# A change to a kernel

A Trainium2 kernel in raw Bass. Each change is traced through the code before it is run; then its result is given, and at the end why.

## The inputs

The reference program's inputs, by name, type and shape:

~~~text
x: float32 [4096, 128]
adj: float32 [4096, 4096]
L0_gnn_kernel: float32 [128, 128]
L0_gnn_bias: float32 [128]
L0_gnn_beta: float32 [4096]
L1_gnn_H_v: float32 [128, 1]
L2_gnn_W: float32 [128, 256]
L2_gnn_b: float32 [128]
L3_gnn_Wq: float32 [128, 128]
L3_gnn_bq: float32 [128]
L3_gnn_Wk: float32 [128, 128]
L3_gnn_bk: float32 [128]
L3_gnn_Wv: float32 [128, 128]
L3_gnn_bv: float32 [128]
L3_gnn_Ws: float32 [128, 128]
L3_gnn_bs: float32 [128]
L3_gnn_Wb: float32 [384, 1]
~~~

## The kernel

This version passes the check below. Parts that the changes do not touch are left out, as marked.

~~~python
from contextlib import ExitStack
import numpy as np
import concourse.bass as bass
from concourse import mybir
F32 = mybir.dt.float32
BF16 = mybir.dt.bfloat16
F16 = mybir.dt.float16
I32 = mybir.dt.int32
ALU = mybir.AluOpType
ACT = mybir.ActivationFunctionType
AX = mybir.AxisListType
P = 128
N = 4096
T = N // P
LEAD = 4
SPREAD = T - LEAD
NB = 8
BW = N // NB
TB = BW // P
# ... lines 20 to 23 left out
C = P // H
NC = N // P
# ... lines 26 to 32 stand in the diff
NBUF2 = 4
STEPS = -(-QUADS // TURN)
BEHIND = TURN + NBUF - 2
FLAT = QUADS + TURN + NBUF
ZERO_ROW = NB * P * T * TB
DB = 3
DT = DB * TB
FIXED = (T - DT) // NBUF2 - 1
PLAIN = T // NBUF - 1
EARLY = 4 * MQ
EACH = (DB * T - EARLY) // (FIXED * NBUF2)
# ... lines 44 to 50 stand in the diff
LOW = 0.1 * NEG
LAST_GROUPS = (0, 2 * TB, 4 * TB, T)
SCALE = float(np.float32(1.0) / np.float32(np.sqrt(C)))
def build(nc, x, adj_rows, k0, b0, beta, hv, w2, b2, wq, bq, wkvs, bkvs, wb, out, h1_table, h2_table, kv_table,
          adj_table, mask_table):
    ctx = ExitStack()
    with ctx:
        def sb(name, shape, dt=F32):
            return ctx.enter_context(nc.sbuf_tensor(name, shape, dt))
        def sem(name):
            return ctx.enter_context(nc.semaphore(name))
        x_sb = sb("x_sb", [P, T, P])
# ... lines 63 to 70 left out
        zeros = sb("zeros", [P, P])
# ... lines 72 to 94 left out
        iota_c = iota_s[:, 0:NC, :]
        iota_r = sb("iota_r", [P, T], F16)
# ... lines 97 to 102 stand in the diff
        pad_node = sb("pad_node", [P, 1])
        pad_row = sb("pad_row", [P, 1])
        from_node = sb("from_node", [P, 1])
        seen = sb("seen", [P, 2, TB, T])
# ... lines 107 to 115 stand in the diff
        chunk = sb("chunk", [P, TB, T], F16)
        present = sb("present", [P, 2, TB, NC])
        more = sb("more", [P, TB, NP])
# ... lines 119 to 122 left out
        bounds = sb("bounds", [P, T + 1], I32)
        step_at = sb("step_at", [P, STEPS])
        step_at2 = sb("step_at2", [P, MOST2])
        steps = sb("steps", [P, 2])
# ... lines 127 to 131 left out
        qval = sb("qval", [P, 3, 3])
# ... lines 133 to 141 stand in the diff
        selfterm = work[:, 16384:20480].rearrange("p (t f) -> p t f", t=T)
# ... lines 143 to 148 left out
        ag = work[:, 29568:30592].rearrange("p (h c n) -> p h c n", h=4, c=HALF)
# ... lines 150 to 152 left out
        ac = work[:, 0:NBUF * QW].rearrange("p (b c n) -> p b c n", b=NBUF, c=QC)
        hg1 = work[:, NBUF * QW:NBUF * QC * (2 * P + 1)].rearrange("p (b c f) -> p b c f", b=NBUF, c=QC)
        hg2 = work[:, 2048:4096].rearrange("p (b c f) -> p b c f", b=NBUF2, c=QC)
        kvg = work[:, 0:NBUF * 2 * QW].rearrange("p (b c f) -> p b c f", b=NBUF, c=QC)
# ... lines 157 to 178 left out
        xr = h_sb
# ... lines 180 to 185 left out
        iotas = sem("iotas")
# ... lines 187 to 189 left out
        flag_ready = sem("flag_ready")
# ... lines 191 to 202 left out
        link_s = sem("link_s")
# ... lines 204 to 212 stand in the diff
        qv_ready = sem("qv_ready")
        qv_done = sem("qv_done")
        tables_ready = sem("tables_ready")
        row_stored = [sem(f"row_stored{b}") for b in range(TB)]
        q_out = sem("q_out")
# ... lines 218 to 223 stand in the diff
        mean_done = sem("mean_done")
# ... lines 225 to 232 left out
        pv_done = {k: sem(f"pv_done{k}") for k in (1, 2, 3)}
# ... lines 234 to 238 left out
        mk_stored = [sem(f"mk_stored{b}") for b in range(2 * NBUF)]
# ... lines 240 to 256 left out
        block = ctx.enter_context(nc.Block())
# ... lines 258 to 282 left out
        link_ln = sem("link_ln")
# ... lines 284 to 291 stand in the diff
                return
            eng.wait_ge(s, value)
        def settle(eng):
            eng.nop(nofuse=True)
        def each_tile(eng, body, n=T):
# ... lines 297 to 301 left out
        def overlapped(eng, head, tail, lead=1, n=T):
# ... lines 303 to 315 left out
        def rows_of_before(k):
            return 4 * T * (k - 2) + 16 if k > 1 else 0
# ... lines 318 to 321 left out
        class Quad:
            def __init__(self, step, u, bufs=NBUF, per=None):
                self.per = per or (TURN if bufs == NBUF else bufs)
                self.bufs, self.u, self.b, self.q = bufs, u % self.per, u % bufs, self.per * step + u
                self.step = step + u // self.per if u // self.per else step
                self.turn = self.per // bufs * step + u // bufs
            def ahead(self, n):
                return Quad(self.step, self.u + n, self.bufs, self.per)
        def further_turns(eng):
            return eng.value_load(stepsi[0:1, 0:1], min_val=1, max_val=STEPS - PLAIN)
        def each_quad(eng, body, further=None):
# ... lines 333 to 340 left out
        def sparse_quads(eng, body, beside=None, between=None):
# ... lines 342 to 348 left out
            last = eng.value_load(stepsi[0:1, 1:2], min_val=FIXED + 1, max_val=MOST2)
# ... lines 350 to 358 left out
        def loads_of_layer_1(g, turns):
            return TURN // NBUF * turns + (1 if g.b < NBUF - 1 else 0)
        USES = PLAIN // 2 + 1
        def mask_buffer(g):
            return (g.q + NBUF) % (2 * NBUF) if isinstance(g.q, int) and g.q < NBUF * PLAIN else NBUF + g.u
        def unstaged(b):
# ... lines 365 to 387 stand in the diff
            def __call__(self, ins):
                self.n += 1
                assert self.n <= self.per
                ins.then_inc(self.s, 1)
                self.dve.wait_ge(self.s, self.base + self.n)
                settle(self.dve)
            def end(self):
                assert self.n == self.per, self.n
# ... lines 396 to 403 left out
        def _(sp):
            block_rows = adj_block
            sp.dma_start(x_sb[:, 0:LEAD, :], lead_rows(x)).then_inc(x_full[0], 16)
            sp.dma_start(x_sb[:, LEAD:T // 2, :], spread_rows(x)[:, 0:T // 2 - LEAD, :]).then_inc(x_full[0], 16)
            sp.dma_start(x_sb[:, T // 2:T, :], spread_rows(x)[:, T // 2 - LEAD:SPREAD, :]).then_inc(x_full[1], 16)
            with nc.allow_non_contiguous_dma(reason="small constants"):
                sp.dma_start(beta_sb[:, 0:LEAD], beta[0:LEAD * P].rearrange("(t p) -> p t", p=P)).then_inc(beta_full, 16)
                sp.dma_start(beta_sb[:, LEAD:T], beta[LEAD * P:N].rearrange("(p t) -> p t", t=SPREAD)).then_inc(beta_full, 16)
# ... lines 412 to 423 left out
            for j, (w, b) in enumerate(zip(wkvs, bkvs)):
                sp.dma_start(wkvs_sb[:, j * P:(j + 1) * P], w).then_inc(ld, 16)
# ... lines 426 to 438 stand in the diff
                    hi = min(width, lo + P)
                    with nc.allow_non_contiguous_dma(reason="a column of zeros"):
                        sp.dma_start(table[N:N + P, lo:hi], zeros[:, 0:hi - lo]).then_inc(pads, 16)
            def store_rows(k):
                table, row, ready = {2: (h2_table, None, post_done[2]),
                                     3: (kv_table, kvrow, post_done[3])}[k]
                with sp.Fori(0, T // TB) as i:
                    for b in range(TB):
                        sp.wait_ge(ready, TB * i + b + 1)
                        rows = table[0:N, :].rearrange("(p m) f -> p m f", p=P)[:, bass.ds(TB * i + b, 1), :]
                        got = h_sb[:, TB * i + b, :] if k == 2 else row[:, b, :]
                        sp.dma_start(rows.rearrange("p m f -> p (m f)"), got).then_inc(row_stored[b], 16)
            def adj_read(eng, k, q):
                if k == 3:
                    eng.wait_ge(s_read, H * q + 1)
                else:
                    s, n = {1: (lgT_ready, 1), 2: (pv_done[2], 2)}[k]
                    eng.wait_ge(s, q + n)
            def load_adj(k):
# ... lines 458 to 464 stand in the diff
                        t = quad_value(sp, quad_tile, q, T)
# ... lines 466 to 473 stand in the diff
                    b = mask_buffer(g)
                    sp.dma_start(mask_table[bass.ds(g.q * P, P), :], mk1[:, b, :]).then_inc(mk_stored[b], 16)
                def mask_stored(g):
                    if isinstance(g.q, int):
                        if g.q == 0:
                            return
                        sp.wait_ge(mk_stored[(g.q - 1 + NBUF) % (2 * NBUF)], 16 * ((g.q - 1) // (2 * NBUF) + 1))
                    else:
                        uses = g.turn - PLAIN + USES + (1 if g.u else 0)
                        sp.wait_ge(mk_stored[NBUF + (g.u - 1) % NBUF], 16 * uses)
                    settle(sp)
                    sp.sem_inc(mk_free, 1)
                def step(g):
                    adj_read(sp, k, g.q)
                    ahead = g.ahead(bufs - 1)
                    if k != 2 and not isinstance(ahead.q, int):
                        load_index(ahead)
# ... lines 491 to 499 stand in the diff
                    mask_stored(end)
                    sp.wait_ge(mk_ready, end.q + 3)
                    for n in range(NBUF - 1):
                        sp.dma_start(mask_table[bass.ds((end.q + n) * P, P), :], mk1[:, 0, :]).then_inc(mk_all, 16)
                    sp.wait_ge(mk_all, 16 * (NBUF - 1))
# ... lines 505 to 510 stand in the diff
                sp.wait_ge(list_read, 2 * n + 4)
                settle(sp)
                first = sp.value_load(pairs[0:1, bass.ds(n, 1)], min_val=0, max_val=QUADS // 2)
                end = sp.value_load(pairs[0:1, bass.ds(n + 1, 1)], min_val=1, max_val=QUADS // 2)
# ... lines 515 to 519 left out
            last = sp.value_load(pairs[0:1, 2 * NB:2 * NB + 1], min_val=1, max_val=QUADS // 2)
            sp.wait_ge(tables_ready, 1)
            sp.wait_ge(pads, 16 * 5)
            sp.wait_ge(adj_pads, 16 * BEHIND)
            for h in range(4):
                sp.wait_ge(ag_stored[h], 16 * last + 16)
                settle(sp)
            turns1 = load_adj(1)
            sp.wait_ge(link_e[1], 1)
# ... lines 529 to 538 left out
            for i in range(GROUPS):
                sp.wait_ge(fin_ready, i + 1)
                lo = FT * i if i else LEAD
                if i == 0:
                    sp.dma_start(lead_rows(out), x_sb[:, 0:LEAD, :]).then_inc(fin_out, 16)
                sp.dma_start(spread_rows(out)[:, lo - LEAD:FT * i + FT - LEAD, :],
                             x_sb[:, lo:FT * i + FT, :]).then_inc(fin_out, 16)
            sp.wait_ge(fin_out, 16 * (GROUPS + 1))
        @block.gpsimd
        def _(pool):
            for s in primed:
                pool.sem_inc(s, 1)
# ... lines 551 to 557 stand in the diff
            nc.gpsimd.iota(step_at[:, :], [[TURN, STEPS]], 0, 0, True).then_inc(iotas, 1)
            nc.gpsimd.iota(step_at2[:, :], [[NBUF2, MOST2]], 0, 0, True).then_inc(iotas, 1)
# ... lines 560 to 566 stand in the diff
            nc.gpsimd.memset(ident[:, :], 0.0).then_inc(cst, 1)
            nc.gpsimd.memset(ones[:, :], 1.0).then_inc(cst, 1)
            nc.gpsimd.memset(zeros[:, :], 0.0).then_inc(cst, 1)
            nc.gpsimd.memset(half_neg[:, :], 0.5 * NEG).then_inc(cst, 1)
# ... lines 571 to 596 stand in the diff
                        in_offset=bass.IndirectOffsetOnAxis(ap=adj_stage[:, h // 2, at:at + 1], axis=0)).then_inc(ag_full[h], 16)
# ... lines 598 to 602 left out
            with pool.Fori(0, 2 * NB) as n:
# ... lines 604 to 606 left out
                end = pool.value_load(pairs[0:1, bass.ds(n + 1, 1)], min_val=1, max_val=QUADS // 2)
                with pool.Fori(first, end) as i:
                    gather_pair(i)
            last = pool.value_load(pairs[0:1, 2 * NB:2 * NB + 1], min_val=1, max_val=QUADS // 2)
            for h in range(4):
# ... lines 612 to 634 stand in the diff
                def step(g):
                    pool.wait_ge(pv_done[k], g.q + 2)
                    gather(g.ahead(bufs - 1))
# ... lines 638 to 642 left out
                turns = further + PLAIN
                for b in range(TB):
                    pool.wait_ge(row_stored[b], rows_of_before(k + 1))
                for b in range(bufs - 1):
                    gather(Quad(0, b, bufs))
                steps = sparse_quads(pool, step) if k == 2 else each_quad(pool, step, further)
                for b in range(bufs - 1):
# ... lines 650 to 656 stand in the diff
            gather_nodes(2)
            pool.wait_ge(link_e[2], 5)
# ... lines 659 to 662 left out
        def _(act):
            def deviations(n, tiles=slice(0, T)):
                act.wait_ge(var_ready, n + 1)
                nc.scalar.activation(lnw[:, 3, tiles], lnw[:, 2, tiles], ACT.Sqrt).then_inc(std_ready, 1)
            def normalise(k):
# ... lines 668 to 670 left out
                def relu(t, b):
# ... lines 672 to 674 left out
                    nc.scalar.activation(to, x_sb[:, t, :], ACT.Relu, bias=nmean[:, bass.ds(t, 1)],
                                         scale=rstd[:, bass.ds(t, 1)]).then_inc(ht_ready[k], 1)
# ... lines 677 to 689 left out
                def store_group(b):
                    tiles = slice(FT * b, FT * b + FT)
# ... lines 692 to 731 left out
            def see(nb, b, first=False, final=False):
# ... lines 733 to 740 left out
                act.wait_ge(flag_ready, nb + 1)
# ... lines 742 to 760 left out
            act.wait_ge(list_read, T + 2)
# ... lines 762 to 769 stand in the diff
                act.wait_ge(mx_ready[1], q + 2)
# ... lines 771 to 773 left out
                nc.scalar.activation(e1[:, g.u % 2, :], ps[:, g.u % 2, :], ACT.Exp, bias=nbest[:, b:b + 1],
                                     accum_out=part[:, b:b + 1]).then_inc(e_ready[1], 1)
            def mask1(g):
                wait(act, mk_free, g.q + 1 - NBUF if isinstance(g.q, int) and g.q < NBUF * PLAIN else g.q + 1)
                nc.scalar.activation(mk1[:, mask_buffer(g), :], ps[:, g.u % 2, :], ACT.Relu, bias=half_neg[:, 0:1],
                                     scale=-1.0).then_inc(mk_ready, 1)
            def turned1(g):
                act.wait_ge(eT_done[1], g.q + 2)
                act.wait_ge(pv_done[1], g.q + 2)
# ... lines 783 to 866 left out
        def _(dve):
# ... lines 868 to 917 left out
            def seen_of(nb):
                return seen[:, bass.ds(nb % 2, 1), :, :].rearrange("p a t m -> p (a t) m")
            def present_of(nb):
# ... lines 921 to 927 stand in the diff
                before, of_tile = (ps[:, 5, 128 * n + 128:128 * n + 256] for n in range(2))
                flat = (lambda a: a[:, :, :].rearrange("p t m -> p (t m)"))
                link(nc.vector.tensor_tensor_scan(flat(run), flat(gate), of_tile, 0.0, ALU.mult, ALU.add))
# ... lines 931 to 953 left out
            def code(nb, j):
# ... lines 955 to 957 left out
                nc.vector.tensor_tensor(coded[:, b, 1, :, :], iota_c, chunk[:, j:j + 1, :]
                                        .to_broadcast([P, NC, T]), ALU.is_equal).then_inc(link_t, 1)
# ... lines 960 to 962 left out
                nc.vector.tensor_tensor(coded[:, b, 0, :, :], coded[:, b, 1, :, :], iota_r[:, :]
                                        .rearrange("p (a m) -> p a m", a=1).to_broadcast([P, NC, T]), ALU.mult).then_inc(coded_ready, 1)
# ... lines 965 to 967 left out
            def lists(nb, j):
# ... lines 969 to 975 stand in the diff
                got, there = ps[:, 7 if j % 2 else 3, P:P + NC], present_of(nb)[:, j, :]
                nc.vector.scalar_tensor_tensor(idxf[:, 0, :], got, from_node[:, 0:1], there, ALU.add, ALU.mult)
                link(nc.vector.scalar_tensor_tensor(idxf[:, 1, :], got, row0[:, bass.ds(n, 1)], there, ALU.add, ALU.mult))
# ... lines 979 to 982 left out
            def number_quads():
# ... lines 984 to 999 left out
# ... lines 1000 to 1009 stand in the diff
                    link(nc.vector.tensor_scalar(step_at[:, :], step_at[:, :], ends[:, T:T + 1], None, ALU.is_lt))
                    nc.vector.tensor_reduce(steps[:, 0:1], step_at[:, :], AX.X, ALU.add)
                    link(nc.vector.tensor_reduce(steps[:, 1:2], below[:, :], AX.X, ALU.add))
                    link(nc.vector.tensor_scalar(steps[:, 0:1], steps[:, 0:1], -1.0 * PLAIN, None, ALU.add))
                    link.end()
                    nc.vector.tensor_copy(stepsi[:, :], steps[:, :]).then_inc(tables_ready, 1)
                    dve.wait_ge(tables_ready, 1)
                return count, tiles, firsts
            def reduce_slot(nb, q):
                dve.wait_ge(slot_full[q], 16 * nb + 16 if not isinstance(nb, int) else 16 * (nb + 1))
# ... lines 1020 to 1085 left out
            for n in range(T // TB // 2):
                t = T // 2 + TB * n
# ... lines 1088 to 1096 stand in the diff
            nc.vector.tensor_scalar(pad_node[:, :], own[:, :], float(N), None, ALU.add)
# ... lines 1098 to 1108 stand in the diff
                block0(nb, nb - 1, nb - 2)
            list_quarters(NB - 2, 3)
# ... lines 1111 to 1120 stand in the diff
            list_quarters(NB - 1, 0)
            count, tiles, firsts = number_quads()
# ... lines 1123 to 1137 left out
            best, grown, nbest, alpha, part = (sm[:, 3 + NBUF * n:3 + NBUF * n + NBUF] for n in range(5))
# ... lines 1139 to 1144 stand in the diff
                link = Link(dve, link_a, 1, q)
                link(nc.vector.tensor_scalar(neg, ac[:, b, :, :].rearrange("p c n -> p (c n)"), 0.0, NEG,
# ... lines 1147 to 1152 left out
            def maxima(g):
# ... lines 1154 to 1162 left out
                nc.vector.tensor_scalar(nbest[:, b:b + 1], best[:, b:b + 1], -1.0, None, ALU.mult).then_inc(mx_ready[1], 1)
# ... lines 1164 to 1198 left out
            nc.vector.tensor_scalar(hmean, hsum, 1.0 / N, None, ALU.mult).then_inc(post_done[1], 1)
# ... lines 1200 to 1202 left out
            nc.vector.tensor_copy(acc, hmean.rearrange("p (a f) -> p a f", a=1)
                                  .to_broadcast([P, T + 1, P])).then_inc(state_reset[1], 1)
# ... lines 1205 to 1208 left out
            end = Quad(each_quad(dve, step1), 0)
            dve.wait_ge(e_ready[1], end.q + 3)
# ... lines 1211 to 1215 left out
            def step2(g):
                q, b = g.q, g.b
                t = quad_value(dve, quad_tile, q + begin2, T)
# ... lines 1219 to 1231 stand in the diff
            for n, rows in enumerate((wkvs_sb, bkvs_bc)):
                ins = nc.vector.tensor_tensor_reduce(out=junks[:, n, :], in0=rows[:, 2 * P:3 * P], in1=wb_bc[:, P:2 * P], scale=1.0,
# ... lines 1234 to 1238 left out
            begin2 = first_sparse(dve)
            def add_block(nb):
                rows = acc[:, TB * nb:TB * nb + TB, :]
# ... lines 1242 to 1303 left out
            def maxima3(g):
# ... lines 1305 to 1308 left out
                nc.vector.tensor_scalar(nbest3[:, b, :], best3[:, b, :], -SCALE, None, ALU.mult).then_inc(mx_ready[3], 1)
                nc.vector.tensor_scalar(capped3[:, (b + 1) % NBUF, :], best3[:, b, :], cap[:, bass.ds(q + 1, 1)], None,
                                        ALU.min).then_inc(cap_ready, 1)
            def turned3(g, c):
                dve.wait_ge(eT_done[3], QC * g.q + c + 2)
                dve.wait_ge(pv_done[3], g.q + 2)
                nc.vector.tensor_copy(eT[:, c, :, :], ps[:, 6, :].rearrange("p (h n) -> p h n", h=H)).then_inc(eT_outd, 1)
            def add_up3(g):
# ... lines 1317 to 1331 left out
                dve.wait_ge(pv_read[3], q + 3)
# ... lines 1333 to 1338 stand in the diff
                    return zed3[:, FT * i:FT * i + FT]
                def outputs(i):
                    tiles = slice(FT * i, FT * i + FT)
# ... lines 1342 to 1350 left out
                    nc.vector.tensor_tensor(sums, sums, xz[:, tiles, :], ALU.add).then_inc(z_ready, 1)
# ... lines 1352 to 1356 left out
                def blend(i):
                    tiles = slice(FT * i, FT * i + FT)
                    dve.wait_ge(scaled, i + 1)
                    nc.vector.tensor_tensor(x_sb[:, tiles, :], out_of(i), x_sb[:, tiles, :], ALU.add).then_inc(fin_ready, 1)
                def blend_tiles(i):
                    dve.wait_ge(gate_ready, i + 1)
                    for j in range(FT):
                        t = FT * i + j
                        ins = nc.vector.scalar_tensor_tensor(x_sb[:, t, :], fin[:, i, j, :], zed3[:, t:t + 1], x_sb[:, t, :],
# ... lines 1366 to 1372 stand in the diff
                    blend(i - 1)
                gate_of(GROUPS - 1)
# ... lines 1375 to 1386 left out
            nc.vector.tensor_scalar(capped3[:, 0, :], best3[:, NBUF - 1, :], cap[:, 0:1], None, ALU.min).then_inc(cap_ready, 1)
            nc.vector.memset(qT[:, T * P:(T + 1) * P], 0.0).then_inc(post_done[3], 1)
# ... lines 1389 to 1395 stand in the diff
                scores(Quad(0, b))
                maxima3(Quad(0, b))
            turned3(Quad(0, 0), 1)
            end = Quad(each_quad(dve, step3, further), 0)
            dve.wait_ge(e_ready[3], H * end.q + H + 3)
            settle(dve)
            finish3()
        @block.tensor
# ... lines 1404 to 1410 stand in the diff
                    return mm(ps[:, 6, :], ones[:, :], h1_rows[:, TB * b:TB * b + TB, 0:P], start=(b == 0), stop=(b == T // TB - 1))
                def turn(t, b):
# ... lines 1413 to 1415 left out
                def multiply(t, b):
                    pe.wait_ge(hT_ready, T * (k - 2) + t + 1)
                    wait(pe, post_done[k], t - 1)
                    rows, bank = hT[:, b % 2, :], 2 + b % 2
# ... lines 1420 to 1528 left out
            def step1(g):
# ... lines 1530 to 1534 left out
                    ins = nc.tensor.transpose(ps[:, 3, c * P:(c + 1) * P], e1[:, g.u % 2, c * P:(c + 1) * P], ident[:, :])
# ... lines 1536 to 1541 stand in the diff
                ins.then_inc(pv_done[1], 1)
            logits(Quad(0, 0))
# ... lines 1544 to 1546 left out
            def neighbours(g):
# ... lines 1548 to 1553 left out
                ins.then_inc(pv_done[2], 1)
# ... lines 1555 to 1578 left out
            last = sparse_quads(pe, neighbours, dense_part, lambda: turn_block(DB - 1))
            pe.wait_ge(pv_read[2], NBUF2 * last + 2)
            project(3)
# ... lines 1582 to 1587 stand in the diff
                    ins = nc.tensor.transpose(ps[:, 0, c * P:(c + 1) * P], kvg[:, b, c, 0:P], ident[:, :])
                ins.then_inc(kT_done, 1)
            def scores(g):
# ... lines 1591 to 1594 left out
                for h in range(H):
                    rows = slice(C * h, C * h + C)
                    mm(ps[:, 1 + h, :], qs[rows, b, :], kT[rows, :], start=True, stop=True).then_inc(s_done, 1)
# ... lines 1598 to 1627 left out
            turns3 = further + PLAIN
# ... lines 1629 to 1634 left out
def kernel(**inputs):
# ... lines 1636 to 1638 left out
    def by_tile(a):
        lead = a[:LEAD * P].reshape((LEAD, P) + a.shape[1:])
# ... lines 1641 to 1647 stand in the diff
        "hv": i["L1_gnn_H_v"], "w2": np.ascontiguousarray(i["L2_gnn_W"].T), "b2": i["L2_gnn_b"],
# ... lines 1649 to 1655 left out
    out = nc.dram_tensor("out_x", (N, P), F32, kind="ExternalOutput").ap()
# ... lines 1657 to 1663 stand in the diff
    r = run_bass_kernel_spmd(nc, [{"in_" + n: np.ascontiguousarray(v) for n, v in arrays.items()}], core_ids=[0])
    return r.results[0]["out_x"]
~~~

## The check

Each version is built for the chip and then run in the instruction-level simulator with its race detector on. The run must end, and the outputs must be finite and agree with the reference within bounds. A version can fail by a data race, a semaphore race, a deadlock, NaN or inf, wrong values, a read of memory that it has not written, or a refusal by the build. The simulator fills memory that was never written with NaN and refuses most reads of bytes that still belong to an earlier tile.

## Change 1, to the kernel above

~~~diff
--- before.py
+++ after.py
@@ -26,7 +26,10 @@
 QC = 4
 QW = QC * P
 HALF = QC // 2
-NP = N // QW
+GC = QC - 1
+GW = GC * P
+PARTS = (HALF, GC - HALF)
+NP = -(-N // GW)
 QUADS = T * NP
 NBUF = 4
 TURN = 4
@@ -44,7 +47,7 @@
 MOST2 = (T - DT) * NP // NBUF2
 FT = 8
 GROUPS = T // FT
-FIN_LINKS = 1 + 4 * GROUPS
+FIN_LINKS = 1 + 5 * GROUPS
 EPS = 1e-5
 NEG = -1e30
 HIGH = 1e30
@@ -97,6 +100,7 @@
         iota_n = sb("iota_n", [P, NC])
         sel = sb("sel", [P, NC])
         gate = sb("gate", [P, TB, T])
+        other = sb("other", [P, TB, 2 * T])
         iota_j = sb("iota_j", [P, TB, NP])
         row0 = sb("row0", [P, T])
         own = sb("own", [P, 1])
@@ -107,9 +111,9 @@
         flag = sb("flag", [P, TB, T], BF16)
         pos = sb("pos", [P, TB, T])
         run = sb("run", [P, TB, T])
-        stage = sb("stage", [P, NBUF, QC], I32)
-        adj_stage = sb("adj_stage", [P, 2, QC], I32)
-        node_flat = sb("node_flat", [P, FLAT * QC], I32)
+        stage = sb("stage", [P, NBUF, GC], I32)
+        adj_stage = sb("adj_stage", [P, 2, GC], I32)
+        node_flat = sb("node_flat", [P, FLAT * GC], I32)
         posi = sb("posi", [P, TB, T], I32)
         sloti = sb("sloti", [P, TB, T], I32)
         slot = sb("slot", [P, TB, T], F16)
@@ -133,9 +137,11 @@
         qdiag = sb("qdiag", [P, 3, P])
         quad_tile = sb("quad_tile", [P, 3 * P], I32)
         quad_first = sb("quad_first", [P, 3 * P])
+        quad_row = sb("quad_row", [P, 3 * P], I32)
+        quad_own = sb("quad_own", [P, 3 * P], I32)
         cap = sb("cap", [P, 3 * P])
         idxf = sb("idxf", [P, 2, NC])
-        adj_flat = sb("adj_flat", [P, FLAT * QC], I32)
+        adj_flat = sb("adj_flat", [P, FLAT * GC], I32)
         pairs = sb("pairs", [P, 2 * NB + 1], I32)
         last_pair = sb("last_pair", [P, 1], I32)
         ring = work[:, 0:4 * 4096].rearrange("p (q m n) -> p q m n", q=NQ, m=MQ)
@@ -204,9 +210,7 @@
         pads = sem("pads")
         adj_pads = sem("adj_pads")
         padded = sem("padded")
-        bounds_ready = sem("bounds_ready")
         adj_staged = sem("adj_staged")
-        first_staged = sem("first_staged")
         staged2 = sem("staged2")
         ag_full = [sem(f"ag_full{h}") for h in range(4)]
         ag_stored = [sem(f"ag_stored{h}") for h in range(4)]
@@ -218,6 +222,7 @@
         ac_full, hg_full = ({k: [sem(f"{name}{k}_{b}") for b in range(n)] for k, n in ((1, NBUF), (2, NBUF2))}
                             for name in ("ac_full", "hg_full"))
         ac_full[3], hg_full[3] = ac_full[1], hg_full[1]
+        own_full = [sem(f"own_full_{b}") for b in range(NBUF)]
         link_a = sem("link_a")
         link_e = {k: sem(f"link_e{k}") for k in (1, 2, 3)}
         state_reset = {k: sem(f"state_reset{k}") for k in (1, 2, 3)}
@@ -284,8 +289,6 @@
         link_up = sem("link_up")
         link_m = sem("link_m")
         link_u = sem("link_u")
-        link_w = sem("link_w")
-        xs_ready = sem("xs_ready")
         NLD = 14
         def wait(eng, s, value):
             if isinstance(value, int) and value <= 0:
@@ -365,23 +368,31 @@
             return PLAIN + (1 if b < NBUF - 1 else 0)
         def adj_loaded(eng, k, g, turns=None):
             if k == 2:
-                eng.wait_ge(ac_full[k][g.b], 16 * (g.turn + 1))
+                eng.wait_ge(ac_full[k][g.b], 48 * (g.turn + 1))
                 return
-            alone = {1: 1, 3: 2}[k]
+            alone = 2
             n = unstaged(g.b)
             if isinstance(g.turn, int) and g.turn < n:
                 loads = alone * (g.turn + 1)
             else:
                 loads = (alone + 1) * (g.turn + 1) - n
-            done = 2 * loads_of_layer_1(g, turns) - n if k == 3 else 0
+            done = 3 * loads_of_layer_1(g, turns) - n if k == 3 else 0
             eng.wait_ge(ac_full[k][g.b], 16 * loads + 16 * done)
         def nodes_gathered(eng, k, g, turns=None):
-            done = 16 * QC * loads_of_layer_1(g, turns) if k == 3 else 0
-            eng.wait_ge(hg_full[k][g.b], 16 * QC * (g.turn + 1) + done)
+            done = 16 * loads_of_layer_1(g, turns) if k == 3 else 0
+            eng.wait_ge(hg_full[k][g.b], 16 * GC * (g.turn + 1) + GC * done)
+        def own_loaded(eng, k, g, turns=None):
+            if k != 2:
+                done = 16 * loads_of_layer_1(g, turns) if k == 3 else 0
+                eng.wait_ge(own_full[g.b], 16 * (g.turn + 1) + done)
+        def tables_of(k):
+            return {1: (hg1, h1_table), 2: (hg2, h2_table), 3: (kvg, kv_table)}[k]
         def half_gathered(eng, i, h):
-            eng.wait_ge(ag_full[h], 32 * i + (64 if h % 2 else 32))
+            eng.wait_ge(ag_full[h], 16 * i + 32 if h % 2 else 32 * i + 32)
         def quad_value(eng, table, q, most):
             return eng.value_load(table[0:1, bass.ds(q, 1)], min_val=0, max_val=most)
+        def part(h):
+            return slice(0, PARTS[h % 2]), slice(h % 2 * HALF * P, (h % 2 * HALF + PARTS[h % 2]) * P)
         class Link:
             def __init__(self, dve, s, per, turn=0):
                 self.dve, self.s, self.per, self.base, self.n = dve, s, per, per * turn, 0
@@ -426,13 +437,15 @@
                 sp.dma_start(bkvs_bc[:, j * P:(j + 1) * P],
                              b.rearrange("(a f) -> a f", a=1).to_broadcast([P, P])).then_inc(ld, 16)
             def store_half(i, h):
-                sp.dma_start(adj_table[bass.ds((2 * i + h // 2) * P + P, P), h % 2 * HALF * P:(h % 2 + 1) * HALF * P]
-                             .rearrange("p (c n) -> p c n", c=HALF), ag[:, h, :, :]).then_inc(ag_stored[h], 16)
+                chunks, columns = part(h)
+                sp.dma_start(adj_table[bass.ds((2 * i + h // 2) * P + P, P), columns]
+                             .rearrange("p (c n) -> p c n", n=P), ag[:, h, chunks, :]).then_inc(ag_stored[h], 16)
             sp.wait_ge(padded, 3)
             for h in range(4):
                 spare = (QUADS + BEHIND + 3 + h // 2) * P
-                sp.dma_start(adj_table[spare:spare + P, h % 2 * HALF * P:(h % 2 + 1) * HALF * P]
-                             .rearrange("p (c n) -> p c n", c=HALF), ag[:, h, :, :]).then_inc(ag_stored[h], 16)
+                chunks, columns = part(h)
+                sp.dma_start(adj_table[spare:spare + P, columns]
+                             .rearrange("p (c n) -> p c n", n=P), ag[:, h, chunks, :]).then_inc(ag_stored[h], 16)
             sp.wait_ge(cst, 5)
             for table, width in ((h1_table, P + 1), (h2_table, P), (kv_table, 2 * P)):
                 for lo in range(0, width, P):
@@ -458,7 +471,7 @@
                 begin = first_sparse(sp) if k == 2 else 0
                 bufs = BUFS[k]
                 def load_index(g):
-                    sp.dma_start(stage[:, g.b, :], node_flat[:, bass.ds(QC * g.q, QC)]).then_inc(ac_full[k][g.b], 16)
+                    sp.dma_start(stage[:, g.b, :], node_flat[:, bass.ds(GC * g.q, GC)]).then_inc(ac_full[k][g.b], 16)
                 def load(g):
                     q, b = g.q + begin, g.b
                     if k == 3:
@@ -466,8 +479,16 @@
                         sp.dma_start(mk[:, b, :], mask_table[bass.ds(q * P, P), :]).then_inc(ac_full[k][b], 16)
                         sp.dma_start(qs[:, b, :], qT[:, bass.ds(t * P, P)]).then_inc(ac_full[k][b], 16)
                         return
-                    sp.dma_start(ac[:, b, :, :], adj_table[bass.ds(q * P + P, P), :]
-                                 .rearrange("p (c n) -> p c n", c=QC)).then_inc(ac_full[k][b], 16)
+                    sp.dma_start(ac[:, b, 0:GC, :], adj_table[bass.ds(q * P + P, P), :]
+                                 .rearrange("p (c n) -> p c n", c=GC)).then_inc(ac_full[k][b], 16)
+                    block = quad_value(sp, quad_own, q, T)
+                    sp.dma_start(ac[:, b, GC, :], adj_rows[bass.ds(block * P + ZERO_ROW, P), :]).then_inc(ac_full[k][b], 16)
+                def load_own(g):
+                    rows, table = tables_of(k)
+                    t = quad_value(sp, quad_row, g.q + begin, T - 1)
+                    own = table[0:N, :].rearrange("(p m) f -> p m f", p=P)[:, bass.ds(t, 1), :]
+                    sp.dma_start(rows[:, g.b, GC, :], own.rearrange("p m f -> p (m f)")).then_inc(
+                        ac_full[k][g.b] if k == 2 else own_full[g.b], 16)
                 def store_mask(g):
                     sp.wait_ge(mk_ready, g.q + 3)
                     settle(sp)
@@ -491,9 +512,17 @@
                     load(ahead)
                     if k == 1:
                         store_mask(g)
+                    sp.wait_ge(pv_done[k], g.q + 2)
+                    settle(sp)
+                    load_own(ahead)
+                    if k == 1:
                         mask_stored(g)
                 for b in range(bufs - 1):
                     load(Quad(0, b, bufs))
+                for b in range(TB):
+                    sp.wait_ge(row_stored[b], rows_of_before(k + 1))
+                for b in range(bufs - 1):
+                    load_own(Quad(0, b, bufs))
                 steps = sparse_quads(sp, step) if k == 2 else each_quad(sp, step)
                 if k == 1:
                     end = Quad(steps, 0)
@@ -505,6 +534,8 @@
                     settle(sp)
                 for b in range(bufs - 1):
                     adj_loaded(sp, k, Quad(steps, b, bufs), steps)
+                    settle(sp)
+                    own_loaded(sp, k, Quad(steps, b, bufs), steps)
                     settle(sp)
                 return steps
             with sp.Fori(0, 2 * NB) as n:
@@ -551,7 +582,7 @@
             nc.gpsimd.iota(iota_s[:, :, :], [[1, P], [0, T]], 0, 0, True).then_inc(iotas, 1)
             nc.gpsimd.iota(iota_r[:, :], [[1, T]], -N // 2, T, True).then_inc(iotas, 1)
             nc.gpsimd.iota(iota_n[:, :], [[P, NC]], 0, 1, True).then_inc(iotas, 1)
-            nc.gpsimd.iota(iota_j[:, :, :], [[0, TB], [QW, NP]], 0, 0, True).then_inc(iotas, 1)
+            nc.gpsimd.iota(iota_j[:, :, :], [[0, TB], [GW, NP]], 0, 0, True).then_inc(iotas, 1)
             nc.gpsimd.iota(row0[:, :], [[P * T * TB, NB], [1, TB]], -ZERO_ROW, -1, True).then_inc(iotas, 1)
             nc.gpsimd.iota(own[:, :], [[0, 1]], 0, 1, True).then_inc(iotas, 1)
             nc.gpsimd.iota(qnum[:, :], [[P, 3]], 0, 1, True).then_inc(iotas, 1)
@@ -560,7 +591,10 @@
             nc.gpsimd.memset(ones_b[:, :], 1.0).then_inc(iotas, 1)
             nc.gpsimd.memset(tri[:, :], 1.0).then_inc(iotas, 1)
             nc.gpsimd.memset(gate[:, :, :], 1.0).then_inc(iotas, 1)
-            pool.wait_ge(iotas, 12)
+            nc.gpsimd.memset(other[:, :, :], 1.0).then_inc(iotas, 1)
+            pool.wait_ge(iotas, 13)
+            nc.gpsimd.affine_select(out=other[:, :, :], in_=other[:, :, :], compare_op=ALU.not_equal, fill=0.0,
+                                    base=-T, pattern=[[-1, TB], [1, 2 * T]], channel_multiplier=0).then_inc(iotas, 1)
             nc.gpsimd.memset(gate[:, :, 0:1], 0.0).then_inc(iotas, 1)
             nc.gpsimd.affine_select(out=tri[:, :], in_=tri[:, :], compare_op=ALU.is_gt, fill=0.0,
                                     base=0, pattern=[[1, P]], channel_multiplier=-1).then_inc(iotas, 1)
@@ -571,26 +605,26 @@
             pool.wait_ge(cst, 4)
             nc.gpsimd.affine_select(out=ident[:, :], in_=ident[:, :], compare_op=ALU.not_equal, fill=1.0,
                                     base=0, pattern=[[-1, P]], channel_multiplier=1).then_inc(cst, 1)
-            nc.gpsimd.iota(node_flat[:, :], [[0, FLAT * QC]], N, 1, True).then_inc(padded, 1)
-            nc.gpsimd.iota(adj_flat[:, :], [[0, FLAT * QC]], ZERO_ROW, 1, True).then_inc(padded, 1)
+            nc.gpsimd.iota(node_flat[:, :], [[0, FLAT * GC]], N, 1, True).then_inc(padded, 1)
+            nc.gpsimd.iota(adj_flat[:, :], [[0, FLAT * GC]], ZERO_ROW, 1, True).then_inc(padded, 1)
             nc.gpsimd.memset(ag[:, :, :, :], 0.0).then_inc(padded, 1)
             pool.wait_ge(padded, 3)
             for h in (1, 3):
                 spare = (QUADS + BEHIND + 1 + h // 2) * P
-                for n in range(2):
-                    pool.dma_start(adj_table[spare:spare + P, n * HALF * P:(n + 1) * HALF * P]
-                                   .rearrange("p (c n) -> p c n", c=HALF), ag[:, h, :, :]).then_inc(ag_full[h], 16)
+                chunks, columns = part(h)
+                pool.dma_start(adj_table[spare:spare + P, columns]
+                               .rearrange("p (c n) -> p c n", n=P), ag[:, h, chunks, :]).then_inc(ag_full[h], 16)
             def place_quad(i, n):
                 pool.wait_ge(ag_stored[2 * n], 16 * i + 16)
                 half_gathered(pool, i - 1, 2 * n + 1)
                 settle(pool)
-                nc.gpsimd.tensor_copy(adj_stage[:, n, :], adj_flat[:, bass.ds(2 * QC * i + QC * n, QC)]).then_inc(adj_staged, 1)
+                nc.gpsimd.tensor_copy(adj_stage[:, n, :], adj_flat[:, bass.ds(2 * GC * i + GC * n, GC)]).then_inc(adj_staged, 1)
             def gather_half(i, h):
                 pool.wait_ge(adj_staged, 2 * i + h // 2 + 1)
                 if h % 2:
                     pool.wait_ge(ag_stored[h], 16 * i + 16)
                 settle(pool)
-                for c in range(HALF):
+                for c in range(PARTS[h % 2]):
                     at = h % 2 * HALF + c
                     nc.gpsimd.indirect_dma_start(
                         out=ag[:, h, c, :], out_offset=None, in_=adj_rows,
@@ -612,23 +646,21 @@
                 half_gathered(pool, last - 1, h)
                 settle(pool)
             def gather_nodes(k):
-                rows, table = {1: (hg1, h1_table), 2: (hg2, h2_table), 3: (kvg, kv_table)}[k]
+                rows, table = tables_of(k)
                 begin = first_sparse(pool) if k == 2 else 0
                 bufs = BUFS[k]
                 def place_index(g):
-                    nc.gpsimd.tensor_copy(stage[:, g.b, :], node_flat[:, bass.ds(QC * (g.q + begin), QC)]).then_inc(first_staged, 1)
+                    nc.gpsimd.tensor_copy(stage[:, g.b, :], node_flat[:, bass.ds(GC * (g.q + begin), GC)]).then_inc(staged2, 1)
                 def gather(g):
                     b = g.b
                     plain = k != 2 and isinstance(g.q, int)
-                    if k == 2 and isinstance(g.q, int) and g.q < NBUF2:
-                        pool.wait_ge(first_staged, b + 1)
-                    elif k == 2:
-                        pool.wait_ge(staged2, g.q - NBUF2 + 1)
+                    if k == 2:
+                        pool.wait_ge(staged2, NBUF2 if isinstance(g.q, int) and g.q < NBUF2 else g.q + 1)
                     elif not plain:
                         adj_loaded(pool, k, g, turns)
                     settle(pool)
-                    for c in range(QC):
-                        at = node_flat[:, QC * g.q + c:QC * g.q + c + 1] if plain else stage[:, b, c:c + 1]
+                    for c in range(GC):
+                        at = node_flat[:, GC * g.q + c:GC * g.q + c + 1] if plain else stage[:, b, c:c + 1]
                         nc.gpsimd.indirect_dma_start(
                             out=rows[:, b, c, :], out_offset=None, in_=table,
                             in_offset=bass.IndirectOffsetOnAxis(ap=at, axis=0)).then_inc(hg_full[k][b], 16)
@@ -650,7 +682,7 @@
                     nodes_gathered(pool, k, Quad(steps, b, bufs), turns)
                     settle(pool)
                 if k == 2:
-                    pool.wait_ge(staged2, bufs * steps)
+                    pool.wait_ge(staged2, bufs * steps + NBUF2)
                     settle(pool)
             pool.wait_ge(pads, 16 * 5)
             gather_nodes(1)
@@ -762,8 +794,8 @@
             settle(act)
             last = act.value_load(pairs[0:1, 2 * NB:2 * NB + 1], min_val=1, max_val=QUADS // 2)
             for n in range(BEHIND):
-                act.dma_start(adj_table[bass.ds(last * (2 * P) + (n + 1) * P, P), :].rearrange("p (c n) -> p c n", c=QC),
-                              zeros[:, :].rearrange("p (a n) -> p a n", a=1).to_broadcast([P, QC, P])).then_inc(adj_pads, 16)
+                act.dma_start(adj_table[bass.ds(last * (2 * P) + (n + 1) * P, P), :].rearrange("p (c n) -> p c n", c=GC),
+                              zeros[:, :].rearrange("p (a n) -> p a n", a=1).to_broadcast([P, GC, P])).then_inc(adj_pads, 16)
             grown, nbest, alpha, part = (sm[:, 3 + NBUF * n:3 + NBUF * n + NBUF] for n in range(1, 5))
             def exps1(g):
                 q, b = g.q, g.b
@@ -921,7 +953,8 @@
                 return present[:, bass.ds(nb % 2, 1), :, :].rearrange("p a t c -> p (a t) c")
             def mark(nb):
                 dve.wait_ge(slot_seen, SEEN * nb + SEEN + 1)
-                nc.vector.tensor_scalar(flag[:, :, :], seen_of(nb)[:, :, :], 0.0, None, ALU.not_equal).then_inc(flag_ready, 1)
+                nc.vector.scalar_tensor_tensor(flag[:, :, :], seen_of(nb)[:, :, :], 0.0, other[:, :, bass.ds(T - TB * nb, T)],
+                                               ALU.not_equal, ALU.mult).then_inc(flag_ready, 1)
             def place(nb):
                 link = Link(dve, link_i, 16, nb)
                 dve.wait_ge(place_done, nb + 1)
@@ -969,7 +1002,7 @@
                 n = nb * TB + j
                 link = Link(dve, link_l, 1, n)
                 begin = dve.value_load(bounds[0:1, bass.ds(n, 1)], min_val=0, max_val=QUADS - NP)
-                place = bass.ds(QC * begin, NC)
+                place = bass.ds(GC * begin, NC)
                 dve.wait_ge(list_read, n + 2)
                 dve.wait_ge(fold_done, n + 1)
                 settle(dve)
@@ -1000,10 +1033,12 @@
                 def tiles():
                     dve.wait_ge(qv_done, 1)
                     link(nc.vector.tensor_copy(quad_tile[:, :], ps[:, 1, 0:3 * P]))
+                    nc.vector.tensor_scalar(quad_row[:, :], quad_tile[:, :], T - 1, None, ALU.min)
                     diagonals(first)
                 def firsts():
                     dve.wait_ge(qv_done, 2)
                     link(nc.vector.tensor_copy(quad_first[:, :], ps[:, 1, 0:3 * P]))
+                    nc.vector.scalar_tensor_tensor(quad_own[:, :], quad_row[:, :], 1.0, quad_first[:, :], ALU.add, ALU.mult)
                     nc.vector.tensor_scalar(cap[:, :], quad_first[:, :], LOW - HIGH, HIGH, ALU.mult, ALU.add)
                     link(nc.vector.tensor_tensor(sparse[:, :], ends[:, T:T + 1], ends[:, DT:DT + 1], ALU.subtract))
                     nc.vector.tensor_scalar(below[:, :], step_at2[:, :], sparse[:, 0:1], None, ALU.is_lt)
@@ -1088,9 +1123,9 @@
                 dve.wait_ge(half_ready, TB * n + TB)
                 nc.vector.tensor_scalar(h_sb[:, t:t + TB, :], h_sb[:, t:t + TB, :], 0.0, None, ALU.max).then_inc(half_relu, 1)
             dve.wait_ge(cst, 5)
-            dve.wait_ge(iotas, 14)
+            dve.wait_ge(iotas, 16)
             dve.wait_ge(padded, 3)
-            link = Link(dve, link_s, 2)
+            link = Link(dve, link_s, 3)
             halves = qdiag[:, 0, 0:2 * NC]
             link(nc.vector.tensor_tensor(halves, ident[:, 0:2 * NC], ident[:, 2 * NC:4 * NC], ALU.add))
             nc.vector.tensor_tensor(sel[:, :], halves[:, 0:NC], halves[:, NC:2 * NC], ALU.add)
@@ -1098,11 +1133,10 @@
             nc.vector.tensor_scalar(pad_row[:, :], own[:, :], float(ZERO_ROW), None, ALU.add)
             nc.vector.tensor_scalar(from_node[:, :], own[:, :], -1.0, -0.5 * N, ALU.mult, ALU.add)
             link(nc.vector.tensor_scalar(row0[:, :], row0[:, :], 0.5 * N * TB, 1.0 / TB, ALU.add, ALU.mult))
-            link.end()
             nc.vector.memset(ends[:, 0:1], 0.0)
             nc.vector.memset(pairs[:, 0:1], 0.0)
-            nc.vector.memset(bounds[:, 0:1], 0.0).then_inc(bounds_ready, 1)
-            dve.wait_ge(bounds_ready, 1)
+            link(nc.vector.memset(bounds[:, 0:1], 0.0))
+            link.end()
             block0(0, None, None)
             block0(1, 0, None)
             with dve.Fori(2, NB) as nb:
@@ -1111,10 +1145,9 @@
             lists(NB - 2, 2)
             lists(NB - 2, 3)
             place(NB - 1)
-            link = Link(dve, link_s, 2, 1)
+            link = Link(dve, link_s, 3, 1)
             link(nc.vector.tensor_scalar(last_pair[:, :], ends[:, T:T + 1], 1.0, None, ALU.add))
             link(nc.vector.tensor_scalar(pairs[:, 2 * NB:2 * NB + 1], last_pair[:, :], 1, None, ALU.logical_shift_right))
-            link.end()
             code(NB - 1, 0)
             update(NB - 1)
             code(NB - 1, 1)
@@ -1139,6 +1172,7 @@
             def logits(g):
                 q, b = g.q, g.b
                 adj_loaded(dve, 1, g)
+                own_loaded(dve, 1, g)
                 nodes_gathered(dve, 1, g)
                 dve.wait_ge(lgT_ready, q + 1)
                 wait(dve, lg_done, q)
@@ -1219,13 +1253,13 @@
                 ahead = g.ahead(NBUF2)
                 nodes_gathered(dve, 2, g)
                 settle(dve)
-                nc.vector.tensor_copy(stage[:, b, :], node_flat[:, bass.ds(QC * (ahead.q + begin2), QC)]).then_inc(staged2, 1)
+                nc.vector.tensor_copy(stage[:, b, :], node_flat[:, bass.ds(GC * (ahead.q + begin2), GC)]).then_inc(staged2, 1)
                 dve.wait_ge(pv_done[2], q + 3)
                 settle(dve)
                 nc.vector.tensor_tensor(acc[:, t, :], acc[:, t, :], ps[:, b, 0:P], ALU.add).then_inc(pv_read[2], 1)
                 dve.wait_ge(pv_read[2], q + 3)
                 settle(dve)
-            link = Link(dve, link_w, 1)
+            link = Link(dve, link_s, 1, 5)
             nc.vector.tensor_tensor(wb_bc[:, 0:P], wb_bc[:, 0:P], wb_bc[:, 2 * P:3 * P], ALU.add)
             link(nc.vector.tensor_tensor(wb_bc[:, P:2 * P], wb_bc[:, P:2 * P], wb_bc[:, 2 * P:3 * P], ALU.subtract))
             link.end()
@@ -1333,6 +1367,7 @@
                 settle(dve)
             def finish3():
                 link = Link(dve, link_e[3], FIN_LINKS)
+                link.n = GROUPS
                 def out_of(i):
                     return fin[:, i, :, :]
                 def zeds(i):
@@ -1366,7 +1401,6 @@
                                                              ALU.mult, ALU.add)
                     ins.then_inc(fin_ready, 1)
                 link(nc.vector.reciprocal(rden3, acc3[:, 0:T, :, C:C + 1].rearrange("p t h a -> p t (h a)")))
-                dve.wait_ge(xs_ready, GROUPS)
                 outputs(0)
                 for i in range(1, GROUPS):
                     outputs(i)
@@ -1389,7 +1423,7 @@
             dve.wait_ge(post_done[3], T)
             for i in range(GROUPS):
                 tiles = slice(FT * i, FT * i + FT)
-                nc.vector.tensor_tensor(x_sb[:, tiles, :], x_sb[:, tiles, :], xr[:, tiles, :], ALU.add).then_inc(xs_ready, 1)
+                nc.vector.tensor_tensor(x_sb[:, tiles, :], x_sb[:, tiles, :], xr[:, tiles, :], ALU.add).then_inc(link_e[3], 1)
             further = further_turns(dve)
             turns3 = further + PLAIN
             for b in range(2):
@@ -1404,7 +1438,7 @@
         def _(pe):
             mm = nc.tensor.matmul
             pe.wait_ge(cst, 5)
-            pe.wait_ge(iotas, 14)
+            pe.wait_ge(iotas, 16)
             def project(k):
                 def add_rows(b):
                     pe.wait_ge(ht_ready[1], TB * b + TB)
@@ -1536,6 +1570,7 @@
                 ins.then_inc(eT_done[1], 1)
                 pe.wait_ge(eT_out[1], q + 2)
                 pe.wait_ge(pv_read[1], q + 1)
+                own_loaded(pe, 1, g)
                 nodes_gathered(pe, 1, g)
                 for c in range(QC):
                     ins = mm(ps[:, 4 + g.u % 2, 0:P], eT[:, c, 0, :], hg1[:, b, c, 0:P], start=(c == 0), stop=(c == QC - 1))
@@ -1582,6 +1617,7 @@
             pe.wait_ge(post_done[3], T)
             def turn_rows(g):
                 q, b = g.q, g.b
+                own_loaded(pe, 3, g, turns3)
                 nodes_gathered(pe, 3, g, turns3)
                 pe.wait_ge(kT_out, q + 1)
                 for c in range(QC):
@@ -1641,7 +1677,8 @@
         return np.concatenate([lead, a[LEAD * P:].reshape((P, SPREAD) + a.shape[1:]).swapaxes(0, 1)])
     tiles = by_tile(by_tile(i["adj"]).reshape(N, N).T).reshape(T, P, NB, TB, P)
     blocks = tiles.transpose(2, 1, 0, 3, 4).reshape(ZERO_ROW, P)
-    blocks = np.concatenate([blocks, np.zeros((P, P), blocks.dtype)])
+    own = [tiles[t, :, t // TB, t % TB, :] for t in range(T)]
+    blocks = np.concatenate([blocks, np.zeros((P, P), blocks.dtype)] + own)
     arrays = {
         "x": i["x"], "adj_rows": blocks,
         "k0": i["L0_gnn_kernel"], "b0": i["L0_gnn_bias"], "beta": i["L0_gnn_beta"],
@@ -1657,7 +1694,7 @@
     h1_table, h2_table, kv_table, adj_table = (
         nc.dram_tensor(n, shape, F32, kind="Internal").ap()
         for n, shape in (("h1_table", (N + P, P + 1)), ("h2_table", (N + P, P)), ("kv_table", (N + P, 2 * P)),
-                         ("adj_table", ((QUADS + BEHIND + 5) * P, QW))))
+                         ("adj_table", ((QUADS + BEHIND + 5) * P, GW))))
     mask_table = nc.dram_tensor("mask_table", ((QUADS + BEHIND + 1) * P, QW), BF16, kind="Internal").ap()
     build(nc, a["x"], a["adj_rows"], a["k0"], a["b0"], a["beta"], a["hv"], a["w2"], a["b2"],
           a["wq"], a["bq"], (a["wk"], a["wv"], a["ws"]), (a["bk"], a["bv"], a["bs"]), a["wb"], out, h1_table, h2_table, kv_table, adj_table, mask_table)
~~~

### Trace

1. Hunks in order.
- Constants: `GC`=3, `GW`=384, `PARTS`=(2,1), `NP`=11, `FIN_LINKS`.
- Buffers: new `other`, `quad_row`, `quad_own`; resized `stage`, `adj_stage`, `node_flat`, `adj_flat`.
- Semaphores: `bounds_ready`, `first_staged`, `link_w`, `xs_ready` go; four `own_full` come.
- Helpers: counts in `adj_loaded`, `nodes_gathered`, `half_gathered`; new `own_loaded`, `tables_of`, `part`.
- SP: split stores, `load` with own block, `load_own`, extra waits.
- Pool: iotas, `other`, spare DMAs, part-sized gathers, `staged2` merged.
- ACT: pads with three chunks.
- DVE: `mark`, `lists`, `quad_row`/`quad_own`, links, `finish3`.
- PE: `iotas` 16, `own_loaded`.
- Host: own blocks appended, `adj_table` width `GW`.

2. Sizes. `QUADS`=32*11=352, `STEPS`=88, `MOST2`=20*11/4=55, `FLAT`=360. The quad tables hold 384 entries, and the furthest lookahead is near 355. `adj_table` has 352+6+5=363 row blocks; the highest spare is 352+6+4=362. Both fit. Semaphores: four removed, four added. SBUF grows about 1 KiB for `other`, 3 KiB for the quad tables and under 1 KiB elsewhere; the total is not printed.

3. Lists. `place = bass.ds(GC * begin, NC)` writes 32 columns while a full tile owns 33. Does column 33 hold stale data? The previous tile starts at least 3 columns earlier and writes 32, so it ends at 3*begin+28. Column 3*begin+32 keeps the pad that the iota wrote. With `begin` at most 341, the write ends at 1055, inside 1080. This place holds.

4. Mask of the own tile. The `affine_select` zeroes where -32 - a + m = 0, so m = 32 + a. `mark` slices from 32 - 4*nb, so the zero lands at m = 4*nb + a, the own tile. nb=0 gives 32..63, nb=2 gives 24..55, nb=7 gives 4..35; all are inside 64. The scalar form computes (seen != 0) * other. Every slice is written before DVE passes `iotas` 16: the old 12 plus one memset is 13, then three further increments.

5. Own block. `blocks` puts zeros at `ZERO_ROW`, then one block per tile. `quad_own = (quad_row + 1) * quad_first` is t+1 on a first quad and 0 otherwise, so row `block * P + ZERO_ROW` picks own adjacency or zeros. `tiles[t, :, t // TB, t % TB, :]` is source lane by destination lane, as in a gathered row. `load_own` takes table row p*32+t, the same view `store_rows` writes. The block enters each tile once. For a padding quad the minimum with T-1 keeps the row legal, and `quad_tile` still sends results to its spare tile.

6. Are `quad_row` and `quad_own` ready? The Trainium skill (the VectorE page) warns that DRAIN does not make a same-engine read-after-write safe. `quad_tile` is linked before `quad_row`. After `quad_row` comes the linked copy of `quad_first`, waited on before `quad_own`. SP waits for `tables_ready`, incremented by a later DVE instruction after further links.

7. `ac_full` counts. Layer 1 brings two DMAs per load, three with an index. Buffer 0 has n=8: turn 0 waits 32, turn 7 waits 256, turn 8 waits 16*(27-8)=304 = 256+48. Layer 3 starts from 3*loads-n, the layer 1 total. Layer 2 issues adjacency, own block and own row on one semaphore: 48 per turn. Could the next turn fill a wait? Layer 2's next load into a buffer follows `pv_done` of its old quad, after PE's wait. `own_full` gains 16 per turn, and layer 3 adds layer 1's count.

8. Is the own row overwritten early? At step q the target is q+3, the buffer of q-1. DVE adds a quad's result at `pv_done[2]` q+3, so `pv_done` q+2 means quad q-1 is finished. `load_own` waits for exactly that, as the pool's gather does. The first three wait on `row_stored` at 16, 144, 272; each `store_rows` adds 8*16=128 per semaphore, which matches. The Trainium skill (the DMA page) says a DMA's data has landed only at the full 16; DVE and PE wait on the full `own_full` before reading in layer 1, PE in layer 3. PE's layer 2 wait is left out.

9. Does SP's added wait close a cycle? Step q waits for mask q, then PE quad q-1, then loads own q+3 and frees a mask slot. PE quad q-1 needs own row q-1, issued at step q-4. Logits of q+1 need step q-2, which needs PE quad q-3. All point backward; the exact ACT/DVE order is partly left out, and the pool already carries the same `pv_done` dependency.

10. Half gathers. Even halves gather two chunks, odd ones one. An odd half is primed by 16; `half_gathered(i-1)` gives 16*i+16, so i=0 passes on the priming, and after pair i the count is 16*i+32. Even halves reach 32*(i+1). Store columns are 0:256 and 256:384, matching `ag` chunks.

11. `staged2` now has two incrementers. The first gathers wait for 4, which only the pool's placements can give, since DVE increments after `nodes_gathered` of quad 0. Quad 4 waits 5 = 4+1; the end waits `bufs * steps + NBUF2`. No ambiguity arises.

12. Links. `link_s`: three links to 3, two to 5, then base 5 and one to 6. `link_e[3]`: four adds give 4, `link.n = GROUPS`, the first link waits 5, so the adds to `x_sb` are complete before `outputs(0)`; the end count 21 equals 1+5*4. The removed `bounds` wait is replaced by the third link.

13. Remaining doubts: the expression `T - TB * nb` on a loop register and SBUF space rest on unprinted things. No fault follows from the printed lines. The riskiest new access is the own-row DMA into a recycled gather buffer, closed by `sp.wait_ge(pv_done[k], g.q + 2)` and by `own_loaded`. The forecast is a pass, with wrong values or a hang as the remaining risk.

Verdict before the run: it passes the check (chance of passing: 77 in 100).

### Result

The version passed the check. It also gave the right result on a Trainium2 chip.

## Why change 1 passed

A near version failed with a semaphore race:

~~~text
SemaphoreRace: DVE (I-12222) increments semaphore 123:staged2 from 4 to 5 and is not ordered after Pool (I-5369)'s wait for it >= 2, which can be met by Pool (I-5316) (incremented it to 2) and also by this update: on hardware the wait may pass after either.
~~~

From that version to this one:

~~~diff
--- before.py
+++ after.py
@@ -656,5 +656,5 @@
                     plain = k != 2 and isinstance(g.q, int)
                     if k == 2:
-                        pool.wait_ge(staged2, g.q + 1)
+                        pool.wait_ge(staged2, NBUF2 if isinstance(g.q, int) and g.q < NBUF2 else g.q + 1)
                     elif not plain:
                         adj_loaded(pool, k, g, turns)
~~~

The easiest place to break was `staged2`, which now has two incrementers. The Pool's `place_index` fills the first indices and DVE's `step2` adds one per quad.

In the near version the gather of quad 1 waited for 2 through `g.q + 1`. DVE's first increment needs only `nodes_gathered` of quad 0, so nothing orders it after the Pool's wait for quad 1, or after the second placement, which that wait counts. The message names that pair: the Pool wait `>= 2`, met by Pool (I-5316), could also be met by DVE (I-12222) raising the count from 4 to 5. The message shows a case of the rule: an increment that a wait does not count, but that can meet it in place of one that it counts, must be ordered after the wait, or after the increments that the wait counts. That an earlier wait on the same engine can settle the value first is inferred from the version that passed.

The passing line waits for `NBUF2`, 4, for quads 0 to 3. The gather of quad 0 is therefore issued only at 4. DVE's 4 to 5 follows that gather, so only Pool placements can bring the count to 4. The waits of quads 1 to 3 find a value already established. Quad 4 waits for 5, and from there only DVE increments. The end wait, `bufs * steps + NBUF2`, counts both. The calls of `place_index` are left out; the count of 4 in the message supports four placements.

The trace in hindsight. Step 11 decided it: the first gathers wait for 4, and DVE's first increment comes only after `nodes_gathered` of quad 0. Steps 8 and 9 rested partly on left-out lines: PE's wait in layer 2 and the exact ACT and DVE order. The simulator pass settles, for this input, the space total, the register expression `T - TB * nb` and the feared hang. The chip run, reported separately, gave the right result. Neither shows what happens to a tile without outside neighbours: not run.

To carry over. When two semaphores are merged so that two engines increment one, check for each early wait whether the second engine's first increment can meet it. A single threshold of the whole initial count, waited for before anything that enables the second engine, closed it here.
